# A change to a kernel

A Trainium2 kernel in Tile. Each change is traced through the code before it is run; then its result is given, and at the end why.

## The inputs

From the reference program:

~~~python
kernel_name = 'mk_gnn_ffn_d1_gnn_r16_c94e8f'
~~~

The reference program's inputs, by name, type and shape:

~~~text
x: float32 [3125, 768]
src: int32 [50000]
dst: int32 [50000]
L0_gnn_W1: float32 [768, 768]
L0_gnn_a_src1: float32 [8, 96]
L0_gnn_a_dst1: float32 [8, 96]
L0_gnn_b1: float32 [768]
L0_gnn_W2: float32 [768, 768]
L0_gnn_a_src2: float32 [1, 768]
L0_gnn_a_dst2: float32 [1, 768]
L0_gnn_b2: float32 [768]
L0_ffn_router_w: float32 [8, 768]
L0_ffn_probe_w: float32 [24, 768]
L0_ffn_router_emb: float32 [8, 24]
L0_ffn_fatigue: float32 [8]
L0_ffn_energy: float32 [8]
L0_ffn_w_fast1: float32 [8, 768, 192]
L0_ffn_w_slow1: float32 [8, 768, 192]
L0_ffn_h_fast1: float32 [8, 768, 192]
L0_ffn_m_gate1: float32 [8]
L0_ffn_b1: float32 [8, 192]
L0_ffn_w_fast2: float32 [8, 192, 768]
L0_ffn_w_slow2: float32 [8, 192, 768]
L0_ffn_h_fast2: float32 [8, 192, 768]
L0_ffn_m_gate2: float32 [8]
L0_ffn_b2: float32 [8, 768]
~~~

## The kernel

This version passes the check below. Parts that the changes do not touch are left out, as marked.

~~~python
import math
from contextlib import ExitStack
import numpy as np
import concourse.bass as bass
import concourse.tile as tile
from concourse import mybir
F32 = mybir.dt.float32
F16 = mybir.dt.float16
I32 = mybir.dt.int32
I16 = mybir.dt.int16
AF = mybir.ActivationFunctionType
OP = mybir.AluOpType
AX = mybir.AxisListType
PSUM = bass.MemoryType.PSUM
DRAM = bass.MemoryType.DRAM
N = 3125
C = 768
E = 50000
NT = 25
NP = NT * 128
OFF = 28
EC = 391
GT = 8
NG = 49
NTL = NG * GT
# ... lines 26 to 32 left out
MT = 56
PA = 14
LT = 22
MA = -(-(2 * (128 * PA - OFF) - 8 * 127) // 128)
W1W = 6 * 2 * 192 + 192
W2W = 4 * C
RR = 41
def window(g):
    d = 3 + 46 * math.sqrt((g + 0.5) / NG * (1 - (g + 0.5) / NG))
    lo = max(0, OFF - 2 * math.ceil(d / 2))
    return lo, min(WIN, OFF + 2 * math.ceil((d + 8) / 2))
def constants():
    p = np.arange(128)
    c16 = np.zeros((128, 448 + MT), np.float16)
    c16[:, :128] = np.eye(128)
    c16[:, 128:192] = np.arange(64)
    c16[:, 192:320] = p[:, None] < p[None, :]
    c16[:, 320:448] = p
    c16[:, 448:] = np.arange(MT)
    c32 = np.zeros((128, 139 + MT + NT), np.float32)
# ... lines 53 to 57 left out
    c32[:, 139:139 + MT] = np.arange(MT)
    c32[:, 139 + MT:139 + MT + NT] = 31 - np.arange(NT)
    w = np.repeat(np.array([window(g) for g in range(NG)]), GT, axis=0)
# ... lines 61 to 66 left out
    return {"c16": c16, "c32": c32, "ce": ce, "shift": shift}
class K:
    pass
def build(tc, a, upto=99):
    nc = tc.nc
    V, A, T, G, SY = nc.vector, nc.scalar, nc.tensor, nc.gpsimd, nc.sync
    es = ExitStack()
    with es:
        per = es.enter_context(tc.tile_pool(name="per", bufs=1))
        dram = es.enter_context(tc.tile_pool(name="dram", bufs=1, space=DRAM))
        pstack = es.enter_context(ExitStack())
        gnn = pstack.enter_context(tc.tile_pool(name="gnn", bufs=1, side="right"))
# ... lines 79 to 84 left out
        tab1 = dtile("tab1", [NP, RW1 // 2], I32)
        tab2 = dtile("tab2", [NP, RW2 // 2], I32)
        c16 = per.tile([128, 448 + MT], F16)
        c32 = per.tile([128, 139 + MT + NT], F32)
        idh = c16[:, 0:128]
        iota64 = c16[:, 128:192]
        tril = c16[:, 192:320]
        iota128 = c16[:, 320:448]
        iota56h = c16[:, 448:]
# ... lines 94 to 98 left out
        iota56 = c32[:, 139:139 + MT]
        rev25 = c32[:, 139 + MT:139 + MT + NT]
        NFL = 256
        flg = per.tile([128, 2, NFL], F32)
        nflag = [0, 0]
        def flag(kind=0):
            nflag[kind] += 1
            return flg[:, kind, nflag[kind] - 1:nflag[kind]]
        idx = gnn.tile([128, NTL], I32)
        drel = gnn.tile([128, NTL], F16)
        alall = g1.tile([128, NT, 16], F32)
        almh = g1.tile([128, NT + 1, 2, 16], F16)
# ... lines 111 to 117 stand in the diff
        w2b = dram.tile([6, 128, 2 * C], F16, name="w2b")
        v2d = dram.tile([2, C], F32, name="v2d")
        tab3 = dtile("tab3", [NP, C], I32)
        rf = per.tile([128, 6, RR], F32)
        lnb = gnn.tile([128, 2], F32)
        def rsqrt_steps(out, var, t, scale, eps=1e-5):
            w = out.shape[1]
            v, y, u = t[:, 0, :w], t[:, 1, :w], t[:, 2, :w]
            V.tensor_scalar(v, var, eps, None, op0=OP.add)
            yield
            V.tensor_scalar(u.bitcast(I32), v.bitcast(I32), 1, None, op0=OP.logical_shift_right)
            yield
            V.tensor_scalar(y.bitcast(I32), u.bitcast(I32), -1.0, float(0x5f3759df), op0=OP.mult, op1=OP.add)
# ... lines 131 to 138 left out
            V.tensor_scalar(out, y, scale, None, op0=OP.mult)
            yield
        def rsqrt(*args):
            for _ in rsqrt_steps(*args):
                pass
        steps = []
        def tick(n=1):
            while steps and n > 0:
                try:
                    next(steps[0])
                    n -= 1
                except StopIteration:
                    steps.pop(0)
        def colmax(pool, pp, out, inp, w):
# ... lines 153 to 155 left out
            V.tensor_reduce(m[:w], ps[:w], op=OP.max, axis=AX.X)
            ps2 = pp.tile([128, 16], F32, name="misc")
            T.matmul(ps2[:, :w], m[:w].to_broadcast([w, 128]), idf[:w, :w], start=True, stop=True)
            V.tensor_copy(out, ps2[:, :w])
        def route_const(one, tn3, q3):
# ... lines 161 to 172 left out
            V.tensor_reduce(gn[:, 0], q3[:, 0:8], op=OP.add, axis=AX.X)
# ... lines 174 to 176 left out
            V.tensor_tensor(gn[:, 1], en, fa, op=OP.subtract)
            return gn
        def route_part(one, rt, gn, tn3, q3, oh, gt, i0, i1):
            n = i1 - i0
            def bt(x):
                return x[:, :, None].to_broadcast([128, n, 8])
            def be(x):
                return x[:, None, :].to_broadcast([128, n, 8])
# ... lines 185 to 189 left out
            r = rt[:, i0:i1]
# ... lines 191 to 194 left out
            V.tensor_reduce(n2[:, 0], q3, op=OP.add, axis=AX.X)
            yield 3
            for _ in rsqrt_steps(n2[:, 1], n2[:, 0], tn3, 1.0, 1e-38):
# ... lines 198 to 219 left out
            for k in range(2):
                V.tensor_reduce(mm_[:, k], lg, op=OP.max, axis=AX.X)
# ... lines 222 to 226 left out
                V.tensor_reduce(ci, q, op=OP.min, axis=AX.X)
# ... lines 228 to 235 left out
            V.tensor_tensor(mm_[:, 1], mm_[:, 1], mm_[:, 0], op=OP.subtract)
# ... lines 237 to 245 left out
        def route(one, rt):
            oh = one.tile([128, 2, NT, 8], F32, name="roh")
# ... lines 248 to 251 left out
            for _ in route_part(one, rt, gn, tn3, q3, oh, gt, 0, NT):
                pass
            return oh, gt, one.tile([128, NT, 8], F32, name="rq")
        with ExitStack() as p1:
            one = p1.enter_context(tc.tile_pool(name="p1c", bufs=1))
            sb = p1.enter_context(tc.tile_pool(name="p1", bufs=2))
            pp = p1.enter_context(tc.tile_pool(name="p1p", bufs=1, space=PSUM))
# ... lines 259 to 265 left out
            rs = one.tile([128, NT], F32)
            nm = one.tile([128, NT], F32)
# ... lines 268 to 273 left out
            def scale(i0, i1):
                yield from rsqrt_steps(rs[:, i0:i1], mv[:, i0:i1, 1], tn, 16.0)
                V.scalar_tensor_tensor(nm[:, i0:i1], mv[:, i0:i1, 0], -1.0, rs[:, i0:i1], op0=OP.mult, op1=OP.mult)
# ... lines 277 to 279 left out
            def norm_hi(i):
                XN[i] = sb.tile([128, C], F32, name="xn")
                A.activation(XN[i], xt.pop(i), AF.Identity, scale=rs[:, i:i + 1], bias=nm[:, i:i + 1])
                XH[i] = sb.tile([128, C], F16, name="xh")
                A.activation(XH[i], XN[i], AF.Copy)
            def norm_lo(i):
                XL[i] = sb.tile([128, C], F16, name="xl")
                (V if i < 2 else G).tensor_tensor(XL[i], XN[i], XH[i], op=OP.subtract)
            def transp(i):
                XT[i] = sb.tile([128, 2, 6, 128], F16, name="xT", bufs=4)
# ... lines 290 to 312 left out
            def mm(i):
                PH[i] = ph = pp.tile([128, 1024], F32, name="ph", bufs=2)
                cols = ((0, 512), (512, C + 16 if i >= VL else C))
                for k in range(6):
                    xh, xl = XT[i][:, 0, k, :], XT[i][:, 1, k, :]
# ... lines 318 to 321 left out
            def mm_v():
                PH["v"] = pv = pp.tile([128, VL, 16], F32, name="misc")
                for i in range(VL):
                    for k in range(6):
                        xh, xl = XT[i][:, 0, k, :], XT[i][:, 1, k, :]
# ... lines 327 to 351 left out
            def fin2(i):
                tb = tbs[i % 3]
                hi, lo = halves(tb)
# ... lines 355 to 503 left out
            dst = one.tile([128, NTL], I32)
# ... lines 505 to 542 left out
            with tc.manual_schedule():
# ... lines 544 to 560 left out
                for tb in tbs:
                    hi, lo = halves(tb)
# ... lines 563 to 671 left out
        mid = gstack.enter_context(tc.tile_pool(name="mid", bufs=1))
# ... lines 673 to 680 left out
        rt = mid.tile([128, NT, RR], F32)
        roh = mid.tile([128, 2, NT, 8], F32)
        rgt = mid.tile([128, 3, NT], F32)
        rse = mid.tile([128, 8], F32)
# ... lines 685 to 694 left out
        def pop(q):
            for j, f in enumerate(q):
                need, name = getattr(f, "need", None), getattr(f, "name", None)
                if getattr(f, "xt", False) and lock[0]:
                    continue
                if need is None or need in done or need[1] < 0:
                    q.pop(j)()
                    done.add(name)
                    return True
            return False
        def front(lp, pp, tab, rw, H, moving, sbufs, share=False):
# ... lines 706 to 708 left out
            def gather(b, t):
                G.indirect_dma_start(out=GB[b % 3][:, t, 0:rw].bitcast(I32), out_offset=None, in_=tab,
                                     in_offset=bass.IndirectOffsetOnAxis(ap=idx[:, GT * b + t:GT * b + t + 1], axis=0))
# ... lines 712 to 718 left out
                ps = pp.tile([128, 512], F32, name="pt")
# ... lines 720 to 765 left out
        with ExitStack() as l1:
            lp = l1.enter_context(tc.tile_pool(name="l1", bufs=2))
            one = l1.enter_context(tc.tile_pool(name="l1c", bufs=1))
            pp = l1.enter_context(tc.tile_pool(name="l1p", bufs=1, space=PSUM))
# ... lines 770 to 783 left out
            def alx(m):
# ... lines 785 to 790 left out
                for r in range(2):
                    o = slice(64 * r, 64 * r + 64)
                    A.activation(ALD[m % 2][o, :, :, r], ps[o, 0:256].rearrange("p (j l c) -> p j l c", j=8, l=2), AF.Copy)
            def moving(b, j, hl):
                jj = 4 * b + j
                return ALD[jj // 8 % 2][:, jj % 8, hl].rearrange("p q c -> p (q c)")
            f = front(lp, pp, tab1, RW1, H1, moving, 3)
            def smm(b, t):
                c0, c1 = window(b)
                if t == 0:
                    Y[b] = pp.tile([128, 2, 512], F32, name="Y", bufs=2)
                    for j in range(2):
                        T.matmul(Y[b][:, j, 0:4 * YW], zero, c16[:, 0:4 * YW], start=True, stop=False, skip_group_check=True)
                y, g, s = Y[b], GB[b % 3], f.S[b, t // 4 * 4]
                for h in range(H1):
                    o = YW * (h % 4) + 8 * t
                    for j, (l, c) in enumerate(((0, 16 + 97 * h), (1, 16 + 97 * h), (0, 16 + HS + 97 * h))):
                        T.matmul(y[:, h // 4, o + c0:o + c1], g[:, t, c:c + 128], s[:, t % 4, l, h, 0:c1 - c0], start=False,
                                 stop=(t == tiles(b) - 1 and j == 2), skip_group_check=True)
            def carry(b):
                y = Y.pop(b)[0:97, :, 0:4 * YW].rearrange("p b (h c) -> p b h c", c=YW)
# ... lines 812 to 816 left out
                A.activation(CY[b % 2][:, :, :, 0:YW - 64], y[:, :, :, 64:], AF.Copy)
            def flip(i):
                RP[i] = pp.tile([128, 2, 512], F32, name="R")
                for h in range(H1):
                    T.transpose(RP[i][:, h // 4, 97 * (h % 4):97 * (h % 4) + 97], QY[i][:, h].rearrange("p u c -> p (u c)"),
                                idf[0:97, 0:97])
                QY.pop(i)
            bg = []
            def pair(i):
                q = K()
                r = RP.pop(i)[:, :, 0:388].rearrange("p b (h c) -> p b h c", c=97)
                tb = TB2[i % 2]
                def d1():
# ... lines 830 to 834 left out
                    V.tensor_tensor(q.t, r[:, :, :, 0:96], rz[:, :, :, None].to_broadcast([128, 2, 4, 96]), op=OP.mult)
                    q.t = q.t.rearrange("p b h c -> p (b h c)")
                    q.e = lp.tile([128, C], F32, name="ee", bufs=1)
                    A.activation(q.e, q.t, AF.Exp, bias=lnb[:, 1:2], scale=2.0 ** -6)
                def d2():
                    V.tensor_scalar(q.t, q.t, 0.0, -64.0, op0=OP.max, op1=OP.add)
                    V.scalar_tensor_tensor(q.e, q.e, 64.0, q.t, op0=OP.min, op1=OP.add)
                    A.activation(tb[:, 16:16 + C], q.e, AF.Copy)
# ... lines 843 to 845 left out
                def d4():
                    V.scalar_tensor_tensor(tb[:, 16 + C:], q.e, 1.0, tb[:, 16:16 + C], op0=OP.mult, op1=OP.subtract,
                                           accum_out=flag())
                def d5():
                    V.tensor_copy(tb[:, 0:4].bitcast(F32), al2[:, i])
                    SY.dma_start(tab2[128 * i:128 * i + 128, :], tb.bitcast(I32))
                bg.extend([d1, d2, lambda: d3(0), lambda: d3(1), d4, d5])
            def some(n):
                while n > 0 and bg:
                    bg.pop(0)()
                    n -= 1
            with tc.manual_schedule():
                for b in range(3):
                    for t in range(GT):
                        f.gather(b, t)
                for it in range(-2, NG + 1):
                    on = lambda d: 0 <= it + d < NG
                    def part(t0, t1):
                        for t in range(t0, min(t1, tiles(it))):
                            smm(it, t)
                            if on(3) and t < tiles(it + 3):
                                f.gather(it + 3, t)
                    if on(1):
                        f.wa(it + 1)
                    if on(-1):
                        carry(it - 1)
                    if it == NG:
                        A.activation(QY[NT - 1].rearrange("p (b h) u c -> p b h u c", b=2)[:, :, :, 1, :], CY[(NG - 1) % 2],
                                     AF.Copy)
                    if on(1):
                        f.wb(it + 1)
                    if on(2):
                        f.oh(it + 2)
                    if on(1):
# ... lines 880 to 882 left out
                    if on(0):
                        part(0, 4)
                    if on(2) and it % 2 == 0:
                        alx((it + 2) // 2)
                    if on(2):
                        f.tr(it + 2)
                    if on(-1) and it % 2 == 0 or it == NG:
                        i = (it - 1) // 2
                        flip(i)
                        pair(i)
                    if on(1):
                        f.build(it + 1, 4, 8)
                    if on(0):
                        part(4, GT)
                    some(2)
                    if on(2):
# ... lines 899 to 904 left out
            V.tensor_reduce(flag(1), k, op=OP.add, axis=AX.XY)
# ... lines 906 to 910 left out
        def drive(gen, bg):
            def run():
                try:
                    bg[next(gen)].append(run)
# ... lines 915 to 918 left out
        for ph in range(2):
            m = (MA, MT - MA)[ph]
            q = K()
            q.idm = mid.tile([128, m], I32, name=f"idm{ph}")
            q.idg = mid.tile([128, m], I32, name=f"idg{ph}")
            q.gs = mid.tile([128, m], F32, name=f"gs{ph}")
            q.ei = mid.tile([128, m], I32, name=f"ei{ph}")
            LS.append(q)
        def lists(one, bank, ph):
            n, m, L = (PA, NT)[ph], (MA, MT - MA)[ph], LS[ph]
            def be(x):
                return x[:, None, :].to_broadcast([128, n, 8])
            valid = [(0, vfirst)] + [(NT - 1, vlast)] * ph
            for k in range(2):
                for i, v in valid[ph:]:
                    V.tensor_scalar(roh[:, k, i], roh[:, k, i], v, None, op0=OP.mult)
                    yield 3
            val = one.tile([128, n, 2, 4], F16, name="val")
            g = rgt[:, 0:2, 0:n].rearrange("p k i -> p i k")
            V.tensor_copy(val[:, :, :, 0], rev25[:, 0:n, None].to_broadcast([128, n, 2]))
            yield 3
            V.tensor_copy(val[:, :, :, 1], rev128[:, :, None].to_broadcast([128, n, 2]))
            yield 3
            V.tensor_scalar(val[:, :, :, 2], g, 1024.0, None, op0=OP.mult)
            yield 3
            V.scalar_tensor_tensor(val[:, :, :, 3], g, 1024.0, val[:, :, :, 2], op0=OP.mult, op1=OP.subtract)
            yield 3
            cnt = one.tile([128, n, 8], F16, name="cnt")
# ... lines 947 to 988 stand in the diff
            V.tensor_copy(tf[:, 0, 1:], ti)
            yield 3
            e1, e2 = iota8[:, :, None].to_broadcast([128, 8, 8]), iota8[:, None, :].to_broadcast([128, 8, 8])
            tq = one.tile([128, 8, 8], F32, name="tq")
            V.tensor_tensor(tq, e1, e2, op=OP.is_gt)
            yield 3
            V.tensor_tensor(tq, tq, tf[:, None, 0, 1:].to_broadcast([128, 8, 8]), op=OP.mult)
            yield 3
            V.tensor_reduce(tf[:, 1, 0:8], tq, op=OP.add, axis=AX.X)
            yield 3
            ts = tf[:, 1, 0:8]
            yield 3
            if ph == 0:
                V.tensor_scalar(rse, ts, -1.0, float(MA), op0=OP.mult, op1=OP.add)
                yield 3
                V.tensor_scalar(rse, rse, 0.0, None, op0=OP.max)
                yield 3
                V.tensor_tensor(rse, rse, tf[:, 0, 1:], op=OP.min)
                yield 3
                V.tensor_copy(tf[:, 2, 1:], ts)
                yield 3
            else:
                V.tensor_tensor(tf[:, 2, 1:], ts, rse, op=OP.subtract)
                yield 3
            lim = one.tile([128, 8], F32, name="lim")
# ... lines 1014 to 1021 stand in the diff
            yield 3
            V.scalar_tensor_tensor(pos, q, 128000.0, pos, op0=OP.mult, op1=OP.add)
            yield 3
            sl = one.tile([128, n, 2], F32, name="sl")
            sli = one.tile([128, n, 2], I32, name="sli")
# ... lines 1027 to 1037 stand in the diff
                yield 3
                V.tensor_scalar(sl[:, i], sl[:, i], q2, None, op0=OP.add)
            yield 3
            V.tensor_copy(sli, sl)
            yield 3
            V.tensor_scalar(sl2, sli, 7, None, op0=OP.logical_shift_right)
            yield 3
            V.tensor_copy(slt, sl2.rearrange("p i k -> p (i k)"))
            yield 3
            V.tensor_scalar(sl2, sli, 127, None, op0=OP.bitwise_and)
            yield 3
            V.tensor_copy(slp, sl2.rearrange("p i k -> p (i k)"))
# ... lines 1050 to 1052 left out
            V.tensor_tensor(eq, iota56[:, 0:m, None].to_broadcast([128, m, 8]), tf[:, None, 1, 0:8].to_broadcast([128, m, 8]),
                            op=OP.is_ge)
            yield 3
            V.tensor_reduce(em, eq, op=OP.add, axis=AX.X)
# ... lines 1057 to 1063 left out
            for n0 in range(0, nn, SG):
# ... lines 1065 to 1068 left out
                V.tensor_tensor(op_[:, 0:w], iota128[:, None, :].to_broadcast([128, w, 128]),
                                slp[:, n0:n0 + w, None].to_broadcast([128, w, 128]), op=OP.is_equal)
                yield 3
                V.tensor_tensor(oe[:, 0:w], iota56h[:, None, 0:m].to_broadcast([128, w, m]),
                                slt[:, n0:n0 + w, None].to_broadcast([128, w, m]), op=OP.is_equal)
                yield 3
                V.tensor_tensor(om[:, 0:w], oe[:, 0:w, None, :].to_broadcast([128, w, 4, m]),
                                vx[:, n0:n0 + w, :, None].to_broadcast([128, w, 4, m]), op=OP.mult)
                yield 4
                lock[0] = ph == 0
                acc = bank()[:, 0:4 * m]
# ... lines 1080 to 1104 left out
        with ExitStack() as l2a:
            pp = l2a.enter_context(tc.tile_pool(name="l2q", bufs=1, space=PSUM))
# ... lines 1107 to 1110 left out
            V.tensor_reduce(mx[:, 0:1], al2[:, :, 0], op=OP.max, axis=AX.X)
            V.tensor_reduce(mx[:, 1:2], al2[:, :, 0], op=OP.min, axis=AX.X)
# ... lines 1113 to 1123 left out
            V.scalar_tensor_tensor(ah[:, 0:NT, 1], alm, 1.0, ah[:, 0:NT, 0], op0=OP.mult, op1=OP.subtract,
# ... lines 1125 to 1130 left out
            for r in range(2):
                o = slice(64 * r, 64 * r + 64)
                A.activation(AL2[o, :, :, :, r], ps[o, :, 0:4 * NT].rearrange("p j (m l c) -> p j m l c", l=2, c=2),
                             AF.Copy)
        qstack.close()
        with ExitStack() as l2:
# ... lines 1137 to 1151 left out
            pp = l2.enter_context(tc.tile_pool(name="l2p", bufs=1, space=PSUM))
            Y, YH, YL, XB = {}, {}, {}, {}
            def moving2(b, j, hl):
                jj = 4 * b + j
                return AL2[:, jj % 8, jj // 8, hl].rearrange("p q c -> p (q c)")
# ... lines 1157 to 1159 left out
            def smm2(b, t):
                c0, c1 = window(b)
                if t == 0:
                    Y[b] = pp.tile([128, 2, 512], F32, name="Y", bufs=2)
                    for j in range(2):
                        T.matmul(Y[b][:, j, 0:(4, 3)[j] * YW], zero, c16[:, 0:(4, 3)[j] * YW], start=True, stop=False,
# ... lines 1166 to 1174 left out
                for l in range(2):
                    T.matmul(chunk(Y[b], 6)[:, o], ones, s[:, t, l, 0, 0:c1 - c0], start=False,
# ... lines 1177 to 1180 left out
            def pair(i):
                q = Q[i] = K()
                def w2mm(k0):
                    if k0 == 0:
                        q.ps = pp.tile([128, 1024], F32, name="X")
                    for k in range(k0, k0 + 3):
                        for j, (y, l) in enumerate(((YH[i], 0), (YH[i], 1), (YL[i], 0))):
# ... lines 1188 to 1192 left out
                    else:
                        bg[1].insert(0, item(x1, ("x1", i), ("ln", i - LG - 2)))
                def x1():
                    q.x = lp.tile([128, C], F32, name="x1", bufs=LG + 2)
                    V.scalar_tensor_tensor(q.x, q.ps[:, 0:C], 2.0 ** -14, XB.pop(i), op0=OP.mult, op1=OP.add)
                    SY.dma_start(out[128 * i:128 * i + 128, :], q.x)
                    if i < LT:
                        bg[1].append(stats)
                def stats():
# ... lines 1202 to 1205 left out
                    if i % LG == LG - 1 or i > 20:
                        steps.append(scale(i // LG * LG if i < 21 else i, i + 1))
                def scale(g, h):
# ... lines 1209 to 1213 left out
                def ln():
                    q.n = lp.tile([128, C], F32, name="xn", bufs=1)
                    A.activation(q.n, q.x, AF.Identity, scale=rs2[:, i:i + 1], bias=nm2[:, i:i + 1])
                    q.t = lp.tile([128, 2 * C], F16, name="xr")
                    A.activation(q.t[:, 0:C], q.n, AF.Copy)
                def lo():
                    V.tensor_tensor(q.t[:, C:], q.n, q.t[:, 0:C], op=OP.subtract)
                    SY.dma_start(tab3[128 * i:128 * i + 128, :], q.t.bitcast(I32))
                    q.T = lp.tile([128, 12, 128], F16, name="xT")
                    bg[2].append(item(lambda: tr(0), None, None, True))
                    bg[2].append(item(lambda: tr(6), ("tr", i), None, True))
# ... lines 1225 to 1232 left out
                def rtr():
                    r = pp.tile([128, 512], F32, name="xt")
                    for k in range(6):
                        for j, (xl, hl) in enumerate(((0, 0), (0, 1), (6, 0))):
                            T.matmul(r[:, 0:RR], q.T[:, k + xl, :], rwh[:, k, hl], start=(k == 0 and j == 0),
                                     stop=(k == 5 and j == 2))
                    A.activation(rt[:, i], r[:, 0:RR], AF.Copy)
                    if i == PA - 1:
                        bg[3].append(drive(first(), bg))
                bg[0].append(item(lambda: w2mm(0), None, ("x1", i - 1)))
                bg[0].append(item(lambda: w2mm(3), ("w2", i), ("half", i)))
            def epi2(u):
# ... lines 1245 to 1262 left out
                lo, hi = OFF if u == 0 else 0, N + OFF - 64 * NG if u == NG else 64
# ... lines 1264 to 1280 left out
            def first():
                yield from route_part(one, rt, gn, tn3, q3, roh, rgt, 0, PA)
                yield from lists(one, lambda: pp.tile([128, 512], F32, name="xt"), 0)
            def load_w(*todo):
                for w, e in todo:
# ... lines 1286 to 1292 left out
            with tc.manual_schedule():
                for b in range(3):
                    for t in range(tiles(b)):
                        f.gather(b, t)
                for it in range(-2, NG + 2):
                    on = lambda d: 0 <= it + d < NG
                    def some(k, n):
                        while n > 0 and pop(bg[k]):
                            n -= 1
                    def part(t0, t1):
                        for t in range(t0, t1):
                            if on(0) and t < tiles(it):
                                smm2(it, t)
                            if on(3) and t < tiles(it + 3):
                                f.gather(it + 3, t)
# ... lines 1308 to 1312 left out
                    if on(1):
# ... lines 1314 to 1318 left out
                    if on(1):
                        f.wb(it + 1)
                    dv()
                    if on(2):
                        f.oh(it + 2)
                    dv()
                    if on(1):
                        f.wc(it + 1)
                    dv()
                    if on(1):
# ... lines 1329 to 1331 left out
                    if on(2):
# ... lines 1333 to 1346 left out
                    if on(2):
                        f.ex(it + 2)
                while any(bg) or steps:
                    tick(3)
                    pop_any = [pop(bg[k]) for k in (0, 0, 1, 2, 1, 2, 1, 4, 3, 3, 3, 3)]
                    assert any(pop_any) or steps
            k = one.tile([128, 1], F32)
            V.tensor_reduce(k, zm, op=OP.min, axis=AX.X)
            V.tensor_scalar(flag(1), k, 4.0, None, op0=OP.is_lt)
        if "d_rt" in a:
            SY.dma_start(a["d_rt"][:, 0:LT], rt[:, 0:LT])
# ... lines 1358 to 1362 left out
        with ExitStack() as m:
            one = m.enter_context(tc.tile_pool(name="moc", bufs=1))
            sb = m.enter_context(tc.tile_pool(name="mo", bufs=2))
            pp = m.enter_context(tc.tile_pool(name="mop", bufs=1, space=PSUM))
# ... lines 1367 to 1380 left out
            def lst(t):
                return (LS[0], t, 128 * PA) if t < MA else (LS[1], t - MA, NP)
            def gather(t):
                L, u, R = lst(t)
                XG[t] = sb.tile([128, 2 * C], F16, name="xg", bufs=4)
                G.indirect_dma_start(out=XG[t].bitcast(I32), out_offset=None, in_=tab3[0:R],
                                     in_offset=bass.IndirectOffsetOnAxis(ap=L.idg[:, u:u + 1], axis=0))
# ... lines 1388 to 1392 left out
            def stage2(t):
                S2[t] = sb.tile([128, 4, C], F16, name="s2", bufs=3)
                r = bass.ds(REG.pop(t), 1)
                V.tensor_copy(S2[t][:, 0:3], w2s[:, r, 0:3].rearrange("p a k c -> p (a k) c"))
                V.tensor_copy(S2[t][0:66, 3], w2s[0:66, r, 3].rearrange("p a c -> p (a c)"))
            def flip(dst, src):
                pt = pp.tile([128, 16, 128], F16, name="pt")
                for k in range(12):
                    T.transpose(pt[:, k + (2 if k > 5 else 0), :], src[:, 128 * k:128 * k + 128], idh)
                A.activation(dst[:, 0:6], pt[:, 0:6], AF.Copy)
                A.activation(dst[:, 6:12], pt[:, 8:14], AF.Copy)
            def tr(t):
                XT2[t] = sb.tile([128, 12, 128], F16, name="xT")
                flip(XT2[t], XG.pop(t))
            def mm1(t):
                HP[t] = pp.tile([128, 512], F32, name="hp", bufs=2)
                hp, s1, xT = HP[t][:, 0:192], S1.pop(t), XT2.pop(t)
                for k in range(6):
                    for j, (xl, hl) in enumerate(((0, 0), (0, 1), (6, 0))):
                        o = (2 * k + hl) * 192
                        T.matmul(hp, xT[:, k + xl, :], s1[:, o:o + 192], start=(k == 0 and j == 0), stop=False)
                T.matmul(hp, on16, s1[:, 12 * 192:], start=False, stop=True)
            def act(t):
                rl = sb.tile([128, 192], F32, name="rl")
                A.activation(rl, HP[t][:, 0:192], AF.Relu, scale=2.0 ** -9)
# ... lines 1418 to 1420 left out
                A.activation(h3[:, 0:384].rearrange("p (l c) -> p l c", l=2), hq[:, None, :].to_broadcast([128, 2, 192]), AF.Copy,
                             accum_out=flag())
                G.tensor_tensor(h3[:, 384:576], hq, h3[:, 0:192], op=OP.subtract)
            def htr(t):
                ps = HP.pop(t).bitcast(F16)[:, 384:].rearrange("p (k c) -> p k c", k=5)
# ... lines 1426 to 1428 left out
                A.activation(HT[t], ps, AF.Copy)
            def mm2(t):
                L, u, R = lst(t)
                y, ht, s2 = yp[:, t % 2], HT.pop(t), S2.pop(t)
                cs = ((0, 512), (512, C)) if t % 2 == 0 else ((0, 256), (256, C))
                for j, (k, w, r) in enumerate(((0, 0, 128), (1, 1, 128), (2, 2, 128), (3, 0, 128), (4, 3, 66))):
                    for n0, n1 in cs:
                        T.matmul(y[:, n0:n1], ht[0:r, k, :], s2[0:r, w, n0:n1], start=(j == 0), stop=(j == 4))
                ys = sb.tile([128, C], F32, name="ys")
                A.activation(ys, y, AF.Copy, scale=L.gs[:, u:u + 1])
                G.indirect_dma_start(out=out[0:R], out_offset=bass.IndirectOffsetOnAxis(ap=L.idm[:, u:u + 1], axis=0),
                                     in_=ys, in_offset=None, compute_op=OP.add, bounds_check=R - 1, oob_is_err=False)
            mv = one.tile([128, NT - LT, 2], F32)
            rs = one.tile([128, NT - LT], F32)
# ... lines 1443 to 1516 stand in the diff
            one = m.enter_context(tc.tile_pool(name="fl", bufs=1))
            pp = m.enter_context(tc.tile_pool(name="flp", bufs=1, space=PSUM))
            k = one.tile([128, NFL], F32)
            V.tensor_scalar(k, flg[:, 0], -1e30, None, op0=OP.is_gt)
            V.scalar_tensor_tensor(k, flg[:, 0], 1e30, k, op0=OP.is_lt, op1=OP.mult)
            b2 = one.tile([128, 3], F32)
            V.tensor_reduce(b2[:, 0:1], k, op=OP.add, axis=AX.X)
            V.tensor_scalar(b2[:, 0:1], b2[:, 0:1], float(NFL), None, op0=OP.is_lt)
            V.tensor_reduce(b2[:, 1:2], flg[:, 1], op=OP.max, axis=AX.X)
            V.tensor_scalar(b2[:, 1:2], b2[:, 1:2], 0.5, None, op0=OP.is_gt)
            bh = one.tile([128, 1], F16)
            V.tensor_tensor(bh, b2[:, 0:1], b2[:, 1:2], op=OP.add)
            ps = pp.tile([128, 1], F32)
            T.matmul(ps, ones, bh, start=True, stop=True)
            V.tensor_copy(bad, ps)
        bv = nc.values_load(bad[0:1, 0:1], min_val=0, max_val=256)
        with tc.If(bv > 0):
            slow(tc, a, dram, c16, c32, rf, route, rsqrt)
def slow(tc, a, dram, c16, c32, rf, route, rsqrt):
    nc = tc.nc
    V, A, T, G, SY = nc.vector, nc.scalar, nc.tensor, nc.gpsimd, nc.sync
    iota128 = c16[:, 320:448]
# ... lines 1539 to 1544 left out
    sr = dram.tile([NP, RR], F32, name="sr")
# ... lines 1546 to 1549 left out
        SY.dma_start(x, bass.AP(tensor=t.tensor, offset=t.offset, ap=[[0, 128], [1, n]]))
        return x
    def norm(sb, x, scale):
# ... lines 1553 to 1558 left out
        rs = sb.tile([128, 1], F32, name="rs")
        rsqrt(rs, mv[:, 1:2], tn, scale)
        n = sb.tile([128, C], F32, name="n")
        V.tensor_scalar(n, x, mv[:, 0:1], rs, op0=OP.subtract, op1=OP.mult)
        return n
    def transposed(sb, pp, x):
        pt = pp.tile([128, 8, 128], F32, name="pt")
        for k in range(6):
            T.transpose(pt[:, k], x[:, 128 * k:128 * k + 128], idf)
        xT = sb.tile([128, 6, 128], F32, name="xT")
        V.tensor_copy(xT, pt[:, 0:6])
        return xT
    def project(src, W, As, Ad, H, ln):
        with ExitStack() as m:
            one = m.enter_context(tc.tile_pool(name="so", bufs=1))
            sb = m.enter_context(tc.tile_pool(name="ss", bufs=1))
            pp = m.enter_context(tc.tile_pool(name="sp", bufs=1, space=PSUM))
# ... lines 1576 to 1578 left out
            with tc.For_i(0, NT, 1) as i:
                x = sb.tile([128, C], F32, name="x")
                SY.dma_start(x, src[bass.ds(i * 128, 128), :])
                n = norm(sb, x, 1.0) if ln else x
                xT = transposed(sb, pp, n)
                ph = pp.tile([128, 1024], F32, name="ph")
                for k in range(6):
                    for n0, n1 in ((0, 512), (512, C)):
                        T.matmul(ph[:, n0:n1], xT[:, k], w[:, k, n0:n1], start=(k == 0), stop=(k == 5))
# ... lines 1588 to 1593 left out
                for v, to in zip(av, (h[:, C:C + H], d[:, 0:H])):
                    V.tensor_tensor(t, h[:, 0:C], v, op=OP.mult)
                    V.tensor_reduce(to, t.rearrange("p (h c) -> p h c", h=H), op=OP.add, axis=AX.X)
                SY.dma_start(sh[bass.ds(i * 128, 128), :], h)
                SY.dma_start(sd[bass.ds(i * 128, 128), :], d)
    def gat(H, bias, last):
        D = C // H
        with ExitStack() as m:
            one = m.enter_context(tc.tile_pool(name="so", bufs=1))
            sb = m.enter_context(tc.tile_pool(name="ss", bufs=1))
            pp = m.enter_context(tc.tile_pool(name="sp", bufs=1, space=PSUM))
            bi = bcast(one, bias, C)
# ... lines 1606 to 1609 left out
            with tc.For_i(0, NT, 1) as b:
# ... lines 1611 to 1613 left out
                with tc.For_i(0, EC, 1) as t:
                    ed = sb.tile([128, 2], I32, name="ed")
# ... lines 1616 to 1620 left out
                    ix = sb.tile([128, 2, 1], I32, name="ix")
# ... lines 1622 to 1624 left out
                    G.indirect_dma_start(out=g, out_offset=None, in_=sh,
                                         in_offset=bass.IndirectOffsetOnAxis(ap=ix[:, 0], axis=0))
                    dd = sb.tile([128, 8], F32, name="dd")
                    G.indirect_dma_start(out=dd, out_offset=None, in_=sd,
                                         in_offset=bass.IndirectOffsetOnAxis(ap=ix[:, 1], axis=0))
# ... lines 1630 to 1632 left out
                    V.tensor_tensor(df[:, 1:2], df[:, 0:1], off, op=OP.subtract)
# ... lines 1634 to 1641 left out
                    for h in range(H):
# ... lines 1643 to 1645 left out
                        V.tensor_reduce(mn[:, 0, h:h + 1], pm, op=OP.max, axis=AX.X)
                    V.tensor_tensor(mn[:, 0], mn[:, 0], mx[:, 0:H], op=OP.max)
                    V.tensor_tensor(mn[:, 1], mx[:, 0:H], mn[:, 0], op=OP.subtract)
# ... lines 1649 to 1657 left out
                    V.tensor_tensor(w, e, pe, op=OP.subtract)
# ... lines 1659 to 1662 left out
                    V.tensor_tensor(gw, g[:, 0:C].rearrange("p (h c) -> p h c", h=H),
                                    w[:, :, None].to_broadcast([128, H, D]), op=OP.mult)
# ... lines 1665 to 1671 left out
                    V.tensor_tensor(av, av, mn[:, 1][:, :, None].to_broadcast([128, H, D]), op=OP.mult)
# ... lines 1673 to 1679 left out
                V.tensor_tensor(r.rearrange("p (h c) -> p h c", h=H), acc[:, 0:C].rearrange("p (h c) -> p h c", h=H),
                                z[:, :, None].to_broadcast([128, H, D]), op=OP.mult)
# ... lines 1682 to 1697 left out
    with ExitStack() as m:
        one = m.enter_context(tc.tile_pool(name="so", bufs=1))
        sb = m.enter_context(tc.tile_pool(name="ss", bufs=1))
        pp = m.enter_context(tc.tile_pool(name="sp", bufs=1, space=PSUM))
        rf256 = one.tile([128, 6, RR], F32)
        V.tensor_scalar(rf256, rf, 256.0, None, op0=OP.mult)
        with tc.For_i(0, NT, 1) as i:
# ... lines 1705 to 1708 left out
            xT = transposed(sb, pp, n)
# ... lines 1710 to 1715 left out
        rt = one.tile([128, NT, RR], F32)
# ... lines 1717 to 1721 left out
        V.tensor_tensor(ge, ge, q, op=OP.add)
        SY.dma_start(sg.rearrange("(i p) c -> p i c", p=128), ge)
    with ExitStack() as m:
        one = m.enter_context(tc.tile_pool(name="so", bufs=1))
        sb = m.enter_context(tc.tile_pool(name="ss", bufs=1))
        pp = m.enter_context(tc.tile_pool(name="sp", bufs=1, space=PSUM))
# ... lines 1728 to 1742 left out
        with tc.For_i(0, NT, 1) as i:
# ... lines 1744 to 1750 left out
            xT = transposed(sb, pp, n)
# ... lines 1752 to 1808 left out
~~~

## The check

Each version is built for the chip and then run in the instruction-level simulator with its race detector on. The run must end, and the outputs must be finite and agree with the reference within bounds. A version can fail by a data race, a semaphore race, a deadlock, NaN or inf, wrong values, a read of memory that it has not written, or a refusal by the build. The simulator fills memory that was never written with NaN and refuses most reads of bytes that still belong to an earlier tile. Tile gives a tile its slot at its first write; tiles of one tag take their slots in the order in which the code first writes them, while other ready work may be reordered; a deadlock over slots is found when the kernel is built.

## Change 1, to the kernel above

~~~diff
--- before.py
+++ after.py
@@ -111,7 +111,7 @@
         shift = g1.tile([128, 8, 2, 128], F16)
         A2b = g1.tile([128, 2, C], F32)
         ones = per.tile([128, 128], F16)
-        zero = gnn.tile([128, 128], F16)
+        zero = per.tile([128, 128], F16)
         rwh = per.tile([128, 6, 2, RR], F16)
         w1d = dram.tile([8, 128, W1W], F16, name="w1d")
         w2d = dram.tile([8, 512, C], F16, name="w2d")
@@ -947,42 +947,28 @@
             V.tensor_tensor(cnt, roh[:, 0, 0:n], roh[:, 1, 0:n], op=OP.add)
             yield 4
             lock[0] = ph == 0
-            pc = bank()[:, 0:16 * n].rearrange("p (j c) -> p j c", j=2)
-            cf = cnt.rearrange("p i e -> p (i e)")
-            T.matmul(pc[:, 0], tril, cf, start=True, stop=True)
-            T.matmul(pc[:, 1], ones, cf, start=True, stop=True)
-            yield 3
-            tot = one.tile([128, 3, n + 1, 8], F32, name="tot")
-            pos = one.tile([128, n, 8], F32, name="pos")
-            V.memset(tot[:, :, 0], 0.0)
-            yield 3
-            V.tensor_copy(tot[:, 0, 1:], pc[:, 1].rearrange("p (i e) -> p i e", e=8))
-            yield 3
-            V.tensor_copy(pos, pc[:, 0].rearrange("p (i e) -> p i e", e=8))
+            pc = bank()[:, 0:8 * n + 8].rearrange("p (i e) -> p i e", e=8)
+            T.matmul(pc, zero, c16[:, 0:8 * n + 8], start=True, stop=False)
+            T.matmul(pc[:, 0:n], tril, cnt, start=False, stop=False)
+            for i in range(n):
+                T.matmul(pc[:, i + 1:], ones, cnt[:, i, None, :].to_broadcast([128, n - i, 8]), start=False, stop=(i == n - 1))
+            yield 3
+            pos = one.tile([128, n + 1, 8], F32, name="pos")
+            V.tensor_copy(pos, pc)
             lock[0] = False
             yield 3
-            src, dst = 0, 1
-            d = 1
-            while d < n + 1:
-                V.tensor_copy(tot[:, dst, 0:d], tot[:, src, 0:d])
-                yield 3
-                V.tensor_tensor(tot[:, dst, d:], tot[:, src, d:], tot[:, src, :n + 1 - d], op=OP.add)
-                yield 3
-                src, dst = dst, 3 - src - dst if src + dst != 3 else 0
-                d *= 2
-                yield 3
-            cum = tot[:, src]
+            cum, pos = pos[:, n], pos[:, 0:n]
             ti = one.tile([128, 8], I32, name="ti")
             tf = one.tile([128, 3, 9], F32, name="tf")
             V.memset(tf[:, :, 0:1], 0.0)
             yield 3
             if ph:
-                V.scalar_tensor_tensor(ti, rse, -128.0, cum[:, n], op0=OP.mult, op1=OP.add)
+                V.scalar_tensor_tensor(ti, rse, -128.0, cum, op0=OP.mult, op1=OP.add)
                 yield 3
                 V.tensor_scalar(ti, ti, 127.0, None, op0=OP.add)
                 yield 3
             else:
-                V.tensor_copy(ti, cum[:, n])
+                V.tensor_copy(ti, cum)
                 yield 3
             V.tensor_scalar(ti, ti, 7, None, op0=OP.logical_shift_right)
             yield 3
@@ -1014,8 +1000,6 @@
             V.tensor_scalar(lim, rse, 128.0, None, op0=OP.mult)
             yield 3
             q = one.tile([128, n, 8], F32, name="q")
-            V.tensor_tensor(pos, pos, cum[:, 0:n], op=OP.add)
-            yield 3
             V.tensor_tensor(q, pos, be(lim), op=OP.is_lt if ph else OP.is_ge)
             yield 3
             V.scalar_tensor_tensor(pos, be(tf[:, 2, 1:]), 128.0, pos, op0=OP.mult, op1=OP.add)
@@ -1027,11 +1011,12 @@
             sl2 = one.tile([128, n, 2], I32, name="sl2")
             slp = one.tile([128, n * 2], F16, name="slp")
             slt = one.tile([128, n * 2], F16, name="slt")
-            for k in range(2):
-                V.tensor_tensor(q, roh[:, k, 0:n], pos, op=OP.mult)
-                yield 3
-                V.tensor_reduce(sl[:, :, k], q, op=OP.add, axis=AX.X)
-                yield 3
+            qq = one.tile([128, n, 2, 8], F32, name="qq")
+            V.tensor_tensor(qq, roh[:, :, 0:n].rearrange("p k i e -> p i k e"), pos[:, :, None, :].to_broadcast([128, n, 2, 8]),
+                            op=OP.mult)
+            yield 3
+            V.tensor_reduce(sl, qq, op=OP.add, axis=AX.X)
+            yield 3
             for i, v in valid:
                 q2 = one.tile([128, 1], F32, name="q2")
                 V.tensor_scalar(q2, v, -128000.0, 128000.0, op0=OP.mult, op1=OP.add)
@@ -1443,74 +1428,87 @@
             nm = one.tile([128, NT - LT], F32)
             tn = one.tile([128, 3, NT - LT], F32)
             def norm_tail():
-                X = []
-                for j in range(NT - LT):
-                    x = sb.tile([128, C], F32, name="xl", bufs=NT - LT)
+                X, B = [], {}
+                n = NT - LT
+                for j in range(n):
+                    x = sb.tile([128, C], F32, name="xl", bufs=n)
                     SY.dma_start(x, out[128 * (LT + j):128 * (LT + j) + 128, :])
                     X.append(x)
-                yield 3
-                for j in range(NT - LT):
+                yield
+                for j in range(n):
                     st = sb.tile([128, 2, 6], F32, name="st")
                     V.bn_stats(st[:, 0], X[j][:, 0:384])
                     V.bn_stats(st[:, 1], X[j][:, 384:768])
                     V.bn_aggr(mv[:, j], st)
-                    yield 3
+                    yield
+                k = 0
                 for _ in rsqrt_steps(rs, mv[:, :, 1], tn, 16.0):
-                    yield 3
+                    k += 1
+                    if k % 4 == 0:
+                        yield
                 V.scalar_tensor_tensor(nm, mv[:, :, 0], -1.0, rs, op0=OP.mult, op1=OP.mult)
-                yield 3
-                for j in range(NT - LT):
-                    n = sb.tile([128, C], F32, name="xn", bufs=1)
-                    A.activation(n, X[j], AF.Identity, scale=rs[:, j:j + 1], bias=nm[:, j:j + 1])
-                    t = sb.tile([128, 2 * C], F16, name="xr", bufs=1)
-                    A.activation(t[:, 0:C], n, AF.Copy)
-                    yield 3
-                    V.tensor_tensor(t[:, C:], n, t[:, 0:C], op=OP.subtract)
-                    i = LT + j
-                    SY.dma_start(tab3[128 * i:128 * i + 128, :], t.bitcast(I32))
-                    yield 3
-                    xT = sb.tile([128, 12, 128], F16, name="xTt", bufs=1)
-                    flip(xT, t)
-                    yield 3
+                yield
+                def ln(j):
+                    b = B[j] = K()
+                    b.n = sb.tile([128, C], F32, name="xn")
+                    A.activation(b.n, X[j], AF.Identity, scale=rs[:, j:j + 1], bias=nm[:, j:j + 1])
+                    b.t = sb.tile([128, 2 * C], F16, name="xr")
+                    A.activation(b.t[:, 0:C], b.n, AF.Copy)
+                def lo(j):
+                    b = B[j]
+                    V.tensor_tensor(b.t[:, C:], b.n, b.t[:, 0:C], op=OP.subtract)
+                    SY.dma_start(tab3[128 * (LT + j):128 * (LT + j) + 128, :], b.t.bitcast(I32))
+                def tp(j):
+                    B[j].T = sb.tile([128, 12, 128], F16, name="xTt", bufs=1)
+                    flip(B[j].T, B[j].t)
+                def rtr(j):
                     r = pp.tile([128, 512], F32, name="rt")
                     for k in range(6):
-                        for j2, (xl, hl) in enumerate(((0, 0), (0, 1), (6, 0))):
-                            T.matmul(r[:, 0:RR], xT[:, k + xl, :], rwh[:, k, hl], start=(k == 0 and j2 == 0),
-                                     stop=(k == 5 and j2 == 2))
-                    A.activation(rt[:, i], r[:, 0:RR], AF.Copy)
-                    yield 3
+                        for i, (xl, hl) in enumerate(((0, 0), (0, 1), (6, 0))):
+                            T.matmul(r[:, 0:RR], B[j].T[:, k + xl, :], rwh[:, k, hl], start=(k == 0 and i == 0),
+                                     stop=(k == 5 and i == 2))
+                    A.activation(rt[:, LT + j], r[:, 0:RR], AF.Copy)
+                for s in range(n + 3):
+                    for d, f in enumerate((ln, lo, tp, rtr)):
+                        if 0 <= s - d < n:
+                            f(s - d)
+                            yield
             def second():
-                yield from norm_tail()
                 yield from route_part(one, rt, gn, tn3, q3, roh, rgt, PA, NT)
                 yield from lists(one, lambda: pp.tile([128, 512], F32, name="rt"), 1)
             with tc.manual_schedule():
-                gen = second()
-                todo = [True]
+                MORE = 3
+                gens = [norm_tail(), second()]
                 def more(n):
-                    for _ in range(n if t > -3 else 0):
-                        if todo and next(gen, None) is None:
-                            todo.clear()
-                for t in range(-6, MT):
+                    if t < -2:
+                        return
+                    if len(gens) == 2:
+                        n = min(n, 1)
+                    while gens and n > 0:
+                        n -= 1
+                        if next(gens[0], 1) == 1:
+                            gens.pop(0)
+                for t in range(-4, MT):
                     on = lambda d: 0 <= t + d < MT
-                    if on(6):
-                        if t + 6 == MA:
+                    if on(4):
+                        while t + 4 == MA and gens:
                             more(1000)
-                        gather(t + 6)
+                        gather(t + 4)
                     if on(3):
                         stage1(t + 3)
                         tr(t + 3)
-                    more(3)
+                    more(MORE)
                     if on(2):
                         mm1(t + 2)
                         act(t + 2)
-                    more(3)
+                    more(MORE)
                     if on(1):
                         htr(t + 1)
                         stage2(t + 1)
-                    more(3)
+                    more(MORE)
                     if on(0):
                         mm2(t)
-                    more(3)
+                    more(MORE)
         gstack.close()
         bad = per.tile([128, 1], I32)
         with ExitStack() as m:
~~~

### Trace

**Step 1. Inventory, in the diff's order.**
- `zero` moves from pool `gnn` to pool `per` (128 fp16 values, 256 bytes a partition).
- `lists`: two matmuls and a doubling scan in `tot` become one PSUM region `pc` of `8 * n + 8` columns. It is filled by a zero matmul, a `tril` matmul and `n` matmuls with `ones`. `pos` gains a row and `cum` becomes one row of it.
- `pos += cum` is removed.
- The slot sums: two multiplies and reduces become one pair over a new tile `qq`.
- `norm_tail` becomes a four-stage pipeline `ln, lo, tp, rtr`. Tags `xn` and `xr` go from one buffer to the pool's two, while `xTt` and PSUM tag `rt` keep one.
- The driver has two generators, a `more` that pops on the value 1, and gathers four trips ahead instead of six.

**Step 2. `zero` and the prefix sums.** The `zero` name is unchanged, and `smm` already reads it; its fill lies in lines left out. Pool `per` stays open through the MoE block, so the second `lists` can read it.

For `n = 25`, the region is 208 fp32 columns, or 832 bytes, inside one 2 KiB bank. `c16[:, 0:208]` lies within its 504 columns and holds finite constants. The first matmul has `start=True` over all 208 columns, so it clears the bits and then sets them; every later one has `start=False` and adds, as the Trainium skill's PSUM page describes.

Matmul `i = 0` adds `cnt[:, 0]` to rows 1..25 (25 rows, broadcast 25). `i = 12` adds to rows 13..25 (13 rows, broadcast 13). `i = 24` adds to row 25 alone. Row r therefore holds the totals of tiles before r plus the strict prefix from `tril`, and row 25 holds the grand total. The `tril` matmul covers only rows 0..24.

Could the removed `pos += cum` lose a term? No: the `ones` matmuls have put it there. `cum, pos = pos[:, n], pos[:, 0:n]` evaluates its right side first, so both views are of the old tile.

Could the missing `skip_group_check` matter? There is one start and one stop in the region, but the check is not printed, so this stays a small doubt.

**Step 3. The slot sums.** `roh[:, :, 0:n]` rearranged is `[128, n, 2, 8]`, `pos` is broadcast over k, and the reduction over the last axis gives `[128, n, 2]`, the shape of `sl`. The values match the old loop. `qq` takes 1600 bytes at n = 25, against 2496 bytes for the removed `tot`.

**Step 4. The driver.** `norm_tail` yields None, and None is not 1, so it continues. The printed yields of `second` are 3 and 4; those left out are not judged. When exhausted, `next` returns the default 1 and pops.

`MA` is ceil((2 * 1764 - 1016) / 128) = 20, so `while t + 4 == MA and gens` drains everything at t = 16 before `gather(20)`, the first to use `LS[1]`. The loop would be needed if two generators remained there, because `more` then cuts n to 1.

`XG` has four buffers and now needs two: `gather(t + 4)` is written while only t + 3 is still unread.

**Step 5. The tail pipeline, by hand.** Here n = 3 and s runs 0..5, with stages taken in the order `ln, lo, tp, rtr`:
- s = 0: ln(0).
- s = 1: ln(1), lo(0).
- s = 2: ln(2), lo(1), tp(0).
- s = 3: lo(2), tp(1), rtr(0).
- s = 4: tp(2), rtr(1).
- s = 5: rtr(2).

Do two buffers suffice for `xn`? ln(2) writes the third `xn` at s = 2, after lo(0) read the first at s = 1. It closes.

Do two suffice for `xr`? ln(2) writes the third `xr` in its second activation at s = 2. The first `xr` is read by lo(0) (the DMA to `tab3`) and also by `flip(B[0].T, B[0].t)` in tp(0). In s = 2, tp(0) comes after ln(2). Slots are held by `xr` 0 (its last reader not yet issued) and `xr` 1 (lo(1) and tp(1) to come). So ln(2) needs a slot whose release waits for an instruction written later.

**Step 6. `xTt`.** `B[j].T = sb.tile([128, 12, 128], F16, name="xTt", bufs=1)` has one slot. At s = 3, tp(1) first writes `xTt` 1 through the activations in `flip`; `xTt` 0 is still to be read by the matmuls of rtr(0), which come after it in the same s. At s = 4 the same holds for tp(2) before rtr(1). The same inversion thus appears on two tags. The old body finished each j before the next began, so one buffer was enough there.

**Step 7. Can reordering save it?** The block is under `with tc.manual_schedule():`, so the work is issued as written. For ln(2), the blocked instruction is `A.activation(b.t[:, 0:C], b.n, AF.Copy)` on ScalarE. The release of `xr` 0 needs tp(0)'s transposes, which write `pt`, a tag with a single buffer.

Each stage is followed by `yield`, and with two generators `more` takes one step a call. Main-loop work, such as `act` or `tr`, therefore stands between ln(2) and tp(0). A `tr` there needs `pt` emptied by ScalarE copies queued behind the blocked activation, which closes a cycle on the engines too.

ScalarE is a strict FIFO by the Trainium skill's tensor-engine page, so nothing behind the blocked activation passes it. Elsewhere `lock[0]` holds back other users of tag `xt` while a bank is still to be read, a sign that written order binds slots here.

**Step 8. Remaining places.** PSUM tag `rt` is used by rtr one tile at a time, its copy issued in the same step, and `second` starts only afterwards. `out` rows from 128 * 22 on are read by the tail, while list 0 adds only below row 1792. The MoE pool grows by 6144 bytes for `xn` and `xr`, less what `lists` saves; the total cannot be formed.

**Step 9. Weighing.** The arithmetic in `lists` holds. The first fault met is ln(2) asking for a third `xr` slot before tp(0) has been issued, followed by tp(1) asking for the one `xTt` slot before rtr(0). Both wait on releases that come later in program order, on every run of the loop. The forecast is a slot deadlock found when the kernel is built; the residual doubt is whether the scheduler could bring the readers forward.

Verdict before the run: it deadlocks (chance of passing: 6 in 100).

### Result

The version deadlocked.

~~~text
DeadlockException: Deadlock detected!
Tile xr_30632 (needed by I-30633, InstActivation from kernel.py::1456) is waiting for a slot of tag 'xr' (without tag= or offset=, a tile's tag is its name) of pool 'mo' (bufs=2); all of that tag's slots are held by xr_30571, xr_30601.
Tile pt_30694 (needed by I-30695, InstMatmult from kernel.py::1386) is waiting for a slot of tag 'pt' (without tag= or offset=, a tile's tag is its name) of pool 'mop' (bufs=1); all of that tag's slots are held by pt_30650.
If the tiles on a line above must be live at the same time, raise bufs= for their tag or give some of them another tag.
  line 1803, in kernel: with tile.TileContext(nc) as tc:
~~~

## Trying a fix

Step 5 found this: xr_30632 is ln(2)'s tile, and xr_30571 and xr_30601 are those of ln(0) and ln(1). The pt line fits step 7's ScalarE queue. Deepest stage first puts tp(0) before ln(2), and also cures step 6's `xTt` without more buffers.

~~~diff
--- before.py
+++ after.py
@@ -1470,5 +1470,5 @@
                     A.activation(rt[:, LT + j], r[:, 0:RR], AF.Copy)
                 for s in range(n + 3):
-                    for d, f in enumerate((ln, lo, tp, rtr)):
+                    for d, f in ((3, rtr), (2, tp), (1, lo), (0, ln)):
                         if 0 <= s - d < n:
                             f(s - d)
~~~

At s = 2 the order becomes tp(0), lo(1), ln(2), and at s = 3 rtr(0) precedes tp(1), so two `xr` slots, two `xn` slots and one `xTt` slot suffice. The stages and the twelve steps stay, and no space is added. The deadlock stopped the build, so the accumulation group in `lists` has not been simulated: its only `stop=True` covers the last row, and `skip_group_check` is absent. That is the main remaining risk. Chance of passing: 85 in 100.

The patched version passed the check.

The patched version passed, so with the stages reversed no slot cycle remains, and the group check feared in the forecast raised nothing; the patched version was not run on a chip. The patch cures the fault and gives up no part of the change: pipeline, buffer counts and step count stay. No run tested the `xTt` inversion of step 6 alone, since the same line reorders both tags, so it is not shown that `xTt` alone would have stopped the build.

## Why change 1 failed

The deciding rule is the one that the check states: a tile gets its slot at its first write, and tiles of one tag are first written in written order. A slot's last reader must therefore not depend on the write that waits for the slot. Before the change each j finished before the next began, so no later tile was written ahead of an earlier tile's reader.

On a chip. The build stops while the instructions are being ordered, so no program exists and nothing reaches a chip.

The trace in hindsight. The forecast was right. Steps 5 and 7 decided it: step 5 found the late reader, and step 7 the `pt` cycle that fits the message. Step 9 takes a release that comes later in program order for a deadlock by itself. A reader on another engine may go ahead of a blocked write, unless it depends on that write. One reason in step 7 is too strong: "the work is issued as written" does not hold across engines, since `pt_30650`, by its number likely written after the blocked `xr_30632`, already holds its slot. The strict FIFO cited there is the queue of a running engine, while this deadlock arose in the build.

Step 7's "a sign that written order binds slots here" is a guess: `lock` guards the earlier phase, and `lists` sets `lock[0] = ph == 0`, False in `second`. That main-loop work with a `tr` falls between `ln(2)` and `tp(0)` depends on yields in left-out lines; the waiting `pt` makes it likely. The second inversion, `xTt` in step 6, is absent from the patched version; the message does not name it. The result settles step 9's doubt about reordering. The patched version settles the group-check doubt in step 2 and the pool space in step 8.

To carry over. When a sequential body becomes a staged pipeline, list for each tag the stage that first writes tile j + bufs and the last stage that reads tile j, and check that the reader does not depend on that write, be it through another tag or through the order on an engine. Writing the reader before that write is a plain way to make sure; running later stages before earlier ones gives that order here.
